# A change to a kernel

A Trainium2 kernel in raw Bass. Each change is traced through the code before it is run; then its result is given, and at the end why.

## The inputs

From the reference program:

~~~python
kernel_name = 'mk_flamingo_gated_d4_seqx_r8_96be85'
~~~

The reference program's inputs, by name, type and shape:

~~~text
x: float32 [4, 256, 256]
ctx_1024: float32 [4, 256, 128]
g_xattn: float32 [4]
g_ffn: float32 [4]
L0_xattn_Wq: float32 [128, 128]
L0_xattn_bq: float32 [128]
L0_xattn_Wk: float32 [128, 128]
L0_xattn_bk: float32 [128]
L0_ffn_gate_w: float32 [64, 256]
L0_ffn_w_gate: float32 [64, 256, 128]
L0_ffn_w_up: float32 [64, 256, 128]
L0_ffn_w_down: float32 [64, 128, 256]
L1_xattn_in_proj_w: float32 [256, 128]
L1_xattn_conv_w: float32 [256, 4]
L1_xattn_conv_b: float32 [256]
L1_xattn_x_proj_w: float32 [40, 256]
L1_xattn_dt_proj_w: float32 [256, 8]
L1_xattn_dt_proj_b: float32 [256]
L1_xattn_A_log: float32 [256, 16]
L1_xattn_D: float32 [256]
L1_ffn_A: float32 [64, 16, 256]
L1_ffn_B: float32 [64, 256, 16]
L1_ffn_W: float32 [256, 256]
L1_ffn_bias: float32 [256]
L2_xattn_Wq: float32 [256, 2048]
L2_xattn_Wk: float32 [128, 2048]
L2_xattn_Wv: float32 [128, 2048]
L2_xattn_Wo: float32 [2048, 256]
L2_xattn_gq: float32 [128]
L2_xattn_gk: float32 [128]
L2_ffn_Wr: float32 [8, 256]
L2_ffn_Wg: float32 [8, 176, 256]
L2_ffn_Wu: float32 [8, 176, 256]
L2_ffn_Wd: float32 [8, 256, 176]
L2_ffn_Wsg: float32 [352, 256]
L2_ffn_Wsu: float32 [352, 256]
L2_ffn_Wsd: float32 [256, 352]
L3_xattn_in_proj_w: float32 [256, 128]
L3_xattn_conv_w: float32 [256, 1, 4]
L3_xattn_conv_b: float32 [256]
L3_xattn_x_proj_w: float32 [40, 256]
L3_xattn_dt_proj_w: float32 [256, 8]
L3_xattn_dt_proj_b: float32 [256]
L3_xattn_A_log: float32 [256, 16]
L3_xattn_D: float32 [256]
L3_ffn_gate_w: float32 [32, 256]
L3_ffn_Wg: float32 [32, 256, 96]
L3_ffn_Wu: float32 [32, 256, 96]
L3_ffn_Wd: float32 [32, 96, 256]
L3_ffn_cWg: float32 [16, 256, 128]
L3_ffn_cWu: float32 [16, 256, 128]
L3_ffn_cWd: float32 [16, 128, 256]
~~~

## The kernel

This version passes the check below. Parts that the changes do not touch are left out, as marked.

~~~python
from contextlib import ExitStack
import concourse.bass as bass
from concourse import mybir
F32 = mybir.dt.float32
BF16 = mybir.dt.bfloat16
I32 = mybir.dt.int32
U32 = mybir.dt.uint32
ALU = mybir.AluOpType
ACT = mybir.ActivationFunctionType
AX_X = mybir.AxisListType.X
ds = bass.ds
P = 128
B, S, D = 4, 256, 256
C = 128
T = B * S
NT = T // P
HD = D // P
TPB = S // P
HALF = 512
# ... lines 20 to 24 left out
class Link:
    def __init__(self, eng, sem):
        self.eng, self.sem, self.base, self.i, self.per, self.n = eng, sem, 0, None, 0, 0
    def enter(self, i, per):
        self.i, self.per, self.n = i, per, 0
    def leave(self, turns):
        assert self.n == self.per, (self.n, self.per)
        self.base += turns * self.per
        self.i = None
    def __call__(self, ins):
        ins.then_inc(self.sem, 1)
        if self.i is None:
            self.base += 1
            self.eng.wait_ge(self.sem, self.base)
        else:
            self.n += 1
            self.eng.wait_ge(self.sem, self.i * self.per + (self.base + self.n))
def flamingo_kernel(nc, A, out):
    with ExitStack() as ctx:
        def sb(name, shape, dt=F32):
            return ctx.enter_context(nc.sbuf_tensor(name, shape, dt))
# ... lines 46 to 48 left out
        bank = [ctx.enter_context(nc.psum_tensor(f"bank{i}", [P, HALF], F32)) for i in range(8)]
        x = sb("x", [P, NT, D])
        y = sb("y", [P, NT, D])
        yT = sb("yT", [P, HD, T])
        ctxT = sb("ctxT", [P, T])
# ... lines 54 to 62 left out
        def area(at, *shape):
            n = 1
            for k in shape:
                n *= k
            assert at + n <= ARENA, (at, n)
            v = arena[:, at:at + n]
            if len(shape) == 2:
                v = v.rearrange("p (a b) -> p a b", a=shape[0])
            elif len(shape) == 3:
                v = v.rearrange("p (a b c) -> p a b c", a=shape[0], b=shape[1])
            return v
# ... lines 74 to 97 left out
        def prep_sp(sp):
# ... lines 99 to 105 left out
            sp.dma_start(gates[:, 0, :], A["g_xattn"].rearrange("(a n) -> a n", a=1).to_broadcast([P, LAYERS])).then_inc(s_ld_g, 16)
            sp.dma_start(gates[:, 1, :], A["g_ffn"].rearrange("(a n) -> a n", a=1).to_broadcast([P, LAYERS])).then_inc(s_ld_g, 16)
            ssm_loads_sp(sp)
        def prep_pool(pool):
            link = pool_link
            link(nc.gpsimd.memset(ident[:, :], 0.0))
            nc.gpsimd.affine_select(out=ident[:, :], in_=ident[:, :], compare_op=ALU.not_equal, fill=1.0, base=0,
                                    pattern=[[-1, P]], channel_multiplier=1).then_inc(s_const, 1)
            nc.gpsimd.memset(minus_half[:, :], -0.5).then_inc(s_const, 1)
        def prep_pe(pe, first, last_group):
            if first == 0:
                pe.wait_ge(s_const, 2)
            for n in range(first, last_group):
                blocks, dst = prep_groups[n]
# ... lines 120 to 137 left out
        def prep_act(act, first, last_group):
            for n in range(first, last_group):
                blocks, dst = prep_groups[n]
                act.wait_ge(s_prep_t, n + 1)
                nc.scalar.copy(dst, bank[n % 2][0:dst.shape[0], 0:dst.shape[1]]).then_inc(s_prep, 1)
# ... lines 143 to 151 left out
        def norm_stats(dve, tiles, updated, count):
            dve.wait_ge(updated, count)
            for i in tiles:
                last = nc.vector.bn_stats(stats[:, i, :], x[:, i, :])
            dve_link(last)
            for j in sorted({i // 2 for i in tiles if i % 2}):
# ... lines 158 to 162 left out
        def norm_dve(dve, k):
            for j in range(NT // 2):
                dve.wait_ge(s_rstd, NT // 2 * k + j + 1)
                for i in (2 * j, 2 * j + 1):
                    nc.vector.tensor_scalar(y[:, i, :], x[:, i, :], moments[:, i, 0:1], rstd[:, i:i + 1],
                                            ALU.subtract, ALU.mult).then_inc(s_y, 1)
# ... lines 169 to 190 left out
        def centered_dve(dve, rows):
# ... lines 192 to 194 left out
            nc.vector.tensor_scalar(rows, rows, moments[0:n, 0, 0:1], None, ALU.subtract).then_inc(s_center[0], 1)
# ... lines 196 to 222 left out
        DI, DS, DR, DC = 256, 16, 8, 4
        HC = DI // P
        NB = 4
        GB = DS // NB
        GROUPS = B * GB * HC
        PAD = 4 + S
        bc_rows = nc.dram_tensor("bc_rows", [2, B, 2 * DS, S], F32, kind="Internal").ap()
        ssm_y = sb("ssm_y", [P, 2, B, HC, S])
        at = SSM_AT
        ssm_delta = area(at, HC, T); at += HC * T
        ssm_du = area(at, HC, T); at += HC * T
# ... lines 234 to 243 left out
        ssm_v = area(at, HC, T); at += HC * T
        ssm_u = area(at, HC, T); at += HC * T
        ssm_lin = area(at, HC, T); at += HC * T
        ssm_e = area(at, HC, T); at += HC * T
# ... lines 248 to 259 left out
        x_dbl = sb("x_dbl", [DR + 2 * DS, T])
# ... lines 261 to 272 left out
        s_ssm_B = [sem(f"s_ssm_B{r}") for r in range(2)]
        s_ssm_C = [sem(f"s_ssm_C{r}") for r in range(2)]
# ... lines 275 to 295 left out
        def ssm_loads_sp(sp):
            for m, name in enumerate(SSM):
# ... lines 298 to 307 left out
                for dst, src in loads:
                    sp.dma_start(dst, src).then_inc(s_ld_ssm, 16)
# ... lines 310 to 380 left out
        def ssm_dt_act(act, m, c):
            nc.scalar.activation(ssm_y[:, m, :, c, :], ssm_u[:, c, :].rearrange("p (b l) -> p b l", b=B), ACT.Copy,
                                 scale=ssm_par[:, 2, m, c:c + 1])
            for h in range(2):
                cols = slice(h * HALF, (h + 1) * HALF)
# ... lines 386 to 389 left out
                act_link(nc.scalar.activation(ssm_e[:, c, cols], ssm_e[:, c, cols], ACT.Exp, scale=-1.0))
                nc.scalar.activation(ssm_delta[:, c, cols], ssm_e[:, c, cols], ACT.Copy, bias=2.0).then_inc(s_sp_e, 1)
# ... lines 392 to 417 left out
        def ssm_dt_part(dve, m, c, part):
# ... lines 419 to 423 left out
            if part < 2:
                cols = slice(part * HALF, (part + 1) * HALF)
# ... lines 426 to 441 left out
        def ssm_load_sp(sp, m, b, g):
            n = m * B * GB + b * GB + g
# ... lines 444 to 450 left out
        def ssm_row_sp(sp, m, b, g, k):
            dst, sems = ((ssm_B, s_ssm_B), (ssm_C, s_ssm_C))[k]
            src = bc_rows[m][ds(b, 1), k * DS + g * NB:k * DS + (g + 1) * NB, :].rearrange("a n l -> a (n l)")
            sp.dma_start(dst[:, g % 2, :], src.to_broadcast([P, NB * S])).then_inc(sems[g % 2], 16)
        def ssm_act(act, m, b, j):
            g, c = j // HC, j % HC
            q = m * GROUPS + b * GB * HC + j
# ... lines 458 to 463 left out
            for n in range(NB):
                last = nc.scalar.activation(ssm_decay[:, j % 2, n * S + 1:(n + 1) * S], ssm_delta[:, c, ds(b * S + 1, S - 1)],
                                            ACT.Exp, scale=ssm_A[:, m, c, NB * g + n:NB * g + n + 1])
            last.then_inc(s_ssm_decay, 1)
        def ssm_in_product(dve, m, b, j):
            g, c = j // HC, j % HC
            q = m * GROUPS + b * GB * HC + j
            turns = (m * B + b) * (GB // 2) + g // 2
            dve.wait_ge(s_ssm_B[g % 2], turns * 16 + 16)
            if not (isinstance(b, int) and m == 0 and b == 0 and j < 1):
                dve.wait_ge(s_ssm_h, q)
            nc.vector.tensor_tensor(ssm_in.rearrange("p (n l) -> p n l", n=NB),
                                    ssm_B[:, g % 2, :].rearrange("p (n l) -> p n l", n=NB),
                                    ssm_du[:, c, ds(b * S, S)].unsqueeze(1).to_broadcast([P, NB, S]),
                                    ALU.mult).then_inc(s_ssm_in, 1)
        def ssm_scan(dve, m, b, j):
            q = m * GROUPS + b * GB * HC + j
# ... lines 481 to 493 left out
        def ssm_hC(eng, ops, m, b, j):
            g = j // HC
            q = m * GROUPS + b * GB * HC + j
            turns = (m * B + b) * (GB // 2) + g // 2
            eng.wait_ge(s_ssm_h, q + 1)
            eng.wait_ge(s_ssm_C[g % 2], turns * 16 + 16)
            if not (isinstance(b, int) and b == 0 and j < 2):
                eng.wait_ge((s_ssm_sum, s_ssm_red)[m], b * GB * HC + (j - 1))
            ops.tensor_tensor(ssm_hC_buf[:, j % 2, :], ssm_h[:, j % 2, :], ssm_C[:, g % 2, :], ALU.mult).then_inc(s_ssm_hC, 1)
        def ssm_pe(pe, m, b, j):
            g, c = j // HC, j % HC
            q = m * GROUPS + b * GB * HC + j
# ... lines 506 to 508 left out
            for n in range(NB):
                last = nc.tensor.matmul(bank[6 + c][:, 0:S], ident[:, :], ssm_hC_buf[:, j % 2, n * S:(n + 1) * S],
                                        start=(g == 0 and n == 0), stop=(g == GB - 1 and n == NB - 1))
            last.then_inc(s_ssm_sum, 1)
        def ssm_out_pool(pool, m, b, j):
            c = j % HC
            q = b * GB * HC + j
# ... lines 516 to 526 left out
            else:
                pool.wait_ge(s_ssm_red, q - 1)
                add(acc, acc, parts[0], ALU.add).then_inc(s_ssm_some[0], 1)
                after(pool, s_ssm_some, b * (GB - 1) * HC + (j - HC + 1))
                add(acc, acc, parts[1], ALU.add).then_inc(s_ssm_red, 1)
        def ssm_out_dve(dve, m, b):
            for c in range(HC):
                dve.wait_ge(s_ssm_red, b * GB * HC + (GB - 1) * HC + c + 1)
                row = ssm_y[:, m, ds(b, 1), c, :].rearrange("p a l -> p (a l)")
                nc.vector.tensor_tensor(row, row, ssm_acc[:, c, :], ALU.add).then_inc(s_ssm_red_y, 1)
        def ssm_sum_dve(dve, m, b):
            dve.wait_ge(s_ssm_sum, m * GROUPS + (b + 1) * GB * HC)
# ... lines 539 to 545 left out
        s_z_x = sem("s_z_x")
# ... lines 547 to 551 left out
        def gated_dve(dve, m, k):
# ... lines 553 to 558 left out
            for b in range(B + 1):
# ... lines 560 to 563 left out
                if b:
                    dve.wait_ge(s_z_t, m * B + b)
                    rows = x[:, TPB * (b - 1):TPB * b, :].rearrange("p a n -> p (a n)")
                    nc.vector.scalar_tensor_tensor(out=rows, in0=bank[b % 2][:, :], scalar=tanh_g[:, 0, 2 * m + 1:2 * m + 2],
                                                   in1=rows, op0=ALU.mult, op1=ALU.add).then_inc(s_z_x, 1)
                    norm_stats(dve, range(TPB * (b - 1), TPB * b), s_z_x, m * B + b)
        def gated_pe(pe, m, turned=None):
            for b in range(B):
                pe.wait_ge(s_z_prod, m * B + b + 1)
                if b >= 2:
                    pe.wait_ge(s_z_x, m * B + b - 1)
# ... lines 575 to 581 left out
        att_q = area(0, T)
        att_k = area(T, T)
        att_e = area(2 * T, 2, TPB, S)
        att_T = area(2 * T + 2 * TPB * S, 2, TPB, S)
# ... lines 586 to 598 left out
        def l0x_pe(pe):
# ... lines 600 to 611 left out
            logits = pair_logits(bank[2], E0, gwT)
# ... lines 613 to 661 left out
        def l0x_act(act):
            for w in range(2):
                for h in range(2):
                    act.wait_ge(s_l0_qkp, 2 * w + h + 1)
                    dst = (att_q, att_k)[w][:, h * HALF:(h + 1) * HALF]
                    nc.scalar.activation(dst, bank[2 + 2 * w + h][:, :], ACT.Identity,
# ... lines 668 to 725 left out
            dve.wait_ge(s_l0_out, b + 1)
            if b == 0:
                dve.wait_ge(s_gate, 1)
            rows = x[:, TPB * b:TPB * (b + 1), :].rearrange("p a b -> p (a b)")
            nc.vector.scalar_tensor_tensor(out=rows, in0=bank[b % 2][:, :], scalar=tanh_g[:, 0, 0:1], in1=rows,
                                           op0=ALU.mult, op1=ALU.add).then_inc(s_l0_x, 1)
            norm_stats(dve, range(TPB * b, TPB * (b + 1)), s_l0_x, b + 1)
        E0, K0, CAP, F0 = 64, 8, 128, 128
        PAIRS = E0 // 2
        RING, WRING, TURN = 4, 8, 8
# ... lines 736 to 742 stand in the diff
        f0_eq = area(at, K0, E0); at += K0 * E0
        F0_W = at
        assert F0_W == F0_W_AT
        f0_wg = area(at, RING, 2, D); at += RING * 2 * D
        f0_wu = area(at, RING, 2, D); at += RING * 2 * D
        f0_wd = area(at, RING, 2, D); at += RING * 2 * D
        f0_xg = area(at, RING, 2, D); at += RING * 2 * D
        f0_xgT = area(at, 2, 2 * D); at += 2 * 2 * D
        f0_sg = area(at, 2, 2 * P); at += 2 * 2 * P
        f0_hT = area(at, 2, 2 * P); at += 2 * 2 * P
# ... lines 753 to 755 left out
        f0_more = area(F0_W, SUMS - 1, NT * D)
# ... lines 757 to 759 left out
        r_oc = arena[:, r_at:r_at + 2 * K0 * CAP].rearrange("p (r k c) -> p r k c", r=2, k=K0)
        r_eq = arena[:, r_at + 2 * K0 * CAP:r_at + 2 * K0 * (CAP + E0)].rearrange("p (r k e) -> p r k e", r=2, k=K0)
        f0_mask = sb("f0_mask", [P, NT, E0], BF16)
        tri = sb("tri", [P, P], BF16)
        ones_b = sb("ones_b", [P, P], BF16)
        iota_e = sb("iota_e", [P, E0])
        iota_c = sb("iota_c", [P, CAP])
        token_1 = sb("token_1", [P, NT])
        slots = sb("slots", [P, E0], I32)
# ... lines 769 to 771 left out
        slot_w = sb("slot_w", [P, E0])
        put = sb("put", [P, E0], I32)
        slot_none = sb("slot_none", [P, E0])
        none_row = sb("none_row", [P, 1])
# ... lines 776 to 798 left out
        s_f0_xgT = sem("s_f0_xgT")
        s_f0_gu = sem("s_f0_gu")
        s_f0_sg = sem("s_f0_sg")
        s_f0_h = sem("s_f0_h")
        s_f0_act = sem("s_f0_act")
        s_f0_d = sem("s_f0_d")
        s_f0_ye = sem("s_f0_ye")
        s_f0_sum = [sem(f"s_f0_sum{a}") for a in range(SUMS)]
        def f0_added(eng, m):
            eng.wait_ge(s_f0_sum[m % SUMS], 16 * (m // SUMS + 1))
# ... lines 809 to 815 stand in the diff
        todo = [w for c in range(HC) for w in f0_work[c]] + [("group", q // TURN, q % TURN) for q in range(GROUPS)]
        cost = [(6.5, 6.9, 3.7)[w[2]] if w[0] == "dt" else 4.75 for w in todo]
        share, spent, f0_work = sum(cost) / PAIRS, 0.0, [[] for n in range(PAIRS)]
        for n in range(PAIRS):
            while todo and (spent + cost[0] / 2 <= share * (n + 1) or n == PAIRS - 1):
                if f0_work[n] and todo[0][0] == "group" and todo[0][2] == 0 and n < PAIRS - 1:
                    break
                f0_work[n].append(todo.pop(0))
                spent += cost.pop(0)
        f0_groups = [[w[1:] for w in work if w[0] == "group"] for work in f0_work]
        START = min(n for n in range(PAIRS) if f0_groups[n])
        def f0_const_pool(pool):
            nc.gpsimd.memset(f0_zero, 0.0).then_inc(s_f0_zero, 1)
            nc.gpsimd.iota(none_row[:, :], [[1, 1]], base=T + 1, channel_multiplier=1, allow_small_or_imprecise_dtypes=True)
            pool_link(nc.gpsimd.memset(tri[:, :], 1.0))
            nc.gpsimd.affine_select(out=tri[:, :], in_=tri[:, :], compare_op=ALU.is_gt, fill=0.0, base=0,
                                    pattern=[[1, P]], channel_multiplier=-1)
# ... lines 833 to 838 stand in the diff
            def load(n):
                for m, name in enumerate(("L0_ffn_w_gate", "L0_ffn_w_up", "L0_ffn_w_down")):
                    if m < 2:
                        src = A[name].rearrange("e (p h) f -> p e (h f)", h=HD)
                    else:
                        src = A[name].rearrange("e f d -> f e d")
                    sp.dma_start(f0_weight(m, n), src[:, ds(2 * n, 2), :]).then_inc(s_f0_w[n % WRING], 16)
            return load
# ... lines 847 to 855 stand in the diff
                load(n)
            sp.wait_ge(s_l0_x, B)
            sp.dma_start(f0_sums[0][0:T, :].rearrange("(i p) d -> p i d", p=P), x[:, :, :]).then_inc(s_f0_init, 16)
            sp.wait_ge(s_y, 2 * NT)
            sp.dma_start(y_rows.rearrange("(i p) d -> p i d", p=P), y[:, :, :]).then_inc(s_f0_yrows, 16)
            for h in range(HD):
                sp.dma_start(l1_Brows.rearrange("p h (a r) -> p h a r", r=R1)[:, h, :, :],
                             A["L1_ffn_B"].rearrange("a (h p) r -> p h a r", p=P)[:, h, :, :]).then_inc(s_l1_ld, 16)
            sp.dma_start(l1_bias[:, :], A["L1_ffn_bias"].rearrange("(a n) -> a n", a=1).to_broadcast([P, D])).then_inc(s_l1_ld, 16)
            sp.wait_ge(s_f0_init, 16)
# ... lines 866 to 874 left out
            for n in range(PAIRS):
# ... lines 876 to 889 left out
                for b, j in f0_groups[n]:
                    g = b * GB + j // HC + 2
                    if j % HC == HC - 1 and g < B * GB:
                        ssm_load_sp(sp, 0, g // GB, g % GB)
            for m in range(E0 - SUMS, E0):
                f0_added(sp, m)
            sp.wait_ge(s_f0_d, PAIRS)
            for b in range(B):
                tiles = slice(TPB * b, TPB * (b + 1))
                for a, rows in enumerate(f0_sums[0:2]):
                    dst = x if a == 0 else f0_more[:, a - 1, :].rearrange("p (i d) -> p i d", d=D)
                    sp.dma_start(dst[:, tiles, :], rows[0:T, :].rearrange("(i p) d -> p i d", p=P)[:, tiles, :]
                                 ).then_inc(s_f0_more[b], 16)
        def f0_pool(pool):
            pool.wait_ge(s_f0_slots, 1)
            pool.wait_ge(s_f0_yrows, 16)
            def gather(n):
                if n >= RING:
                    pool.wait_ge(s_f0_T, n - RING + 1)
                for e in range(2):
                    nc.gpsimd.indirect_dma_start(
                        out=f0_xg[:, n % RING, e, :], out_offset=None, in_=y_rows,
                        in_offset=bass.IndirectOffsetOnAxis(ap=slots[:, 2 * n + e:2 * n + e + 1], axis=0),
                        oob_is_err=True).then_inc(s_f0_xg[n % RING], 16)
            def scatter(n):
                pool.wait_ge(s_f0_ye, n + 1)
                if n == 0:
                    pool.wait_ge(s_f0_clear, 16 * CLEARS)
                    pool.wait_ge(s_f0_init, 16)
                for e in range(2):
                    m = 2 * n + e
                    if m >= SUMS:
                        f0_added(pool, m - SUMS)
                    nc.gpsimd.indirect_dma_start(
                        out=f0_sums[m % SUMS], out_offset=bass.IndirectOffsetOnAxis(ap=put[:, m:m + 1], axis=0),
                        in_=f0_ye[:, n % RING, e * D:(e + 1) * D], in_offset=None, oob_is_err=True, compute_op=ALU.add).then_inc(s_f0_sum[m % SUMS], 16)
# ... lines 926 to 931 left out
        def f0_pe(pe):
            pe.wait_ge(s_f0_mask, 1)
            pe.wait_ge(s_f0_const, 1)
            for i in range(NT):
                for j in range(i + 1):
                    last = nc.tensor.matmul(bank[3][:, i * E0:(i + 1) * E0], tri[:, :] if j == i else ones_b[:, :],
                                            f0_mask[:, j, :], start=(j == 0), stop=(j == i))
            last.then_inc(s_f0_rank, 1)
            for i in range(NT):
# ... lines 941 to 946 left out
                for k in range(K0):
                    last = nc.tensor.matmul(bank[2][:, 0:2 * E0], r_oc[:, i % 2, k, :], r_rhs[:, i % 2, k, :],
# ... lines 949 to 1000 left out
        def f0_act_eng(act):
            act.wait_ge(s_f0_top, 1)
            for i in range(NT):
                last = nc.scalar.activation(f0_prob[:, i, :], bank[2][:, i * E0:(i + 1) * E0], ACT.Exp,
                                            bias=f0_top[:, i:i + 1], scale=rstd[:, i:i + 1], accum_out=f0_sum[:, i:i + 1])
# ... lines 1006 to 1008 left out
            for i in range(NT):
# ... lines 1010 to 1014 left out
                nc.scalar.activation(r_rhs[:, i % 2, :, 0:E0], r_eq[:, i % 2, :, :], ACT.Copy, scale=token_1[:, i:i + 1])
                for k in range(K0):
                    last = nc.scalar.activation(r_rhs[:, i % 2, k, E0:2 * E0], r_eq[:, i % 2, k, :], ACT.Copy,
                                                scale=f0_w[:, i, k:k + 1])
# ... lines 1019 to 1024 left out
            def silu(n, r, m):
# ... lines 1026 to 1028 left out
                nc.scalar.activation(f0_sg[:, m, :], bank[2 + m][:, 0:2 * P], ACT.Tanh,
                                     scale=0.5).then_inc(s_f0_sg, 1)
            def evict(n, r, m):
# ... lines 1032 to 1035 left out
                for e in range(2):
                    last = nc.scalar.activation(f0_ye[:, r, e * D:(e + 1) * D], bank[4 + m][:, e * D:(e + 1) * D], ACT.Copy,
                                                scale=slot_w[:, 2 * n + e:2 * n + e + 1])
                last.then_inc(s_f0_ye, 1)
            act.wait_ge(s_f0_clear, 16 * CLEARS)
# ... lines 1041 to 1054 left out
        def f0_more_act(act):
            for m in range(E0 - SUMS, E0):
                f0_added(act, m)
            for b in range(B):
                tiles = slice(TPB * b, TPB * (b + 1))
                more = f0_more[:, SUMS - 2, :].rearrange("p (i d) -> p i d", d=D)
                rows = f0_sums[SUMS - 1][0:T, :].rearrange("(i p) d -> p i d", p=P)
                nc.scalar.dma_start(more[:, tiles, :], rows[:, tiles, :]).then_inc(s_f0_more[b], 16)
        def f0_dve(dve):
# ... lines 1064 to 1073 left out
            dve_link(nc.vector.tensor_tensor(f0_prob[:, :, :], f0_prob[:, :, :],
                                             f0_sum[:, :].unsqueeze(2).to_broadcast([P, NT, E0]), ALU.mult))
# ... lines 1076 to 1088 left out
            dve.wait_ge(s_f0_clear, 16 * CLEARS)
            for i in range(NT):
                if i >= 2:
                    dve.wait_ge(s_f0_rhs, i - 1)
                nc.vector.tensor_tensor(r_eq[:, i % 2, :, :], iota_e[:, :].unsqueeze(1).to_broadcast([P, K0, E0]),
                                        f0_if[:, i, :].unsqueeze(2).to_broadcast([P, K0, E0]),
                                        ALU.is_equal).then_inc(s_f0_eq, 1)
                dve.wait_ge(s_f0_eq, i + 1)
                dve_link(nc.vector.tensor_tensor(
                    prod, r_eq[:, i % 2, :, :], bank[3][:, i * E0:(i + 1) * E0].unsqueeze(1).to_broadcast([P, K0, E0]),
# ... lines 1099 to 1102 left out
                nc.vector.tensor_tensor(r_oc[:, i % 2, :, :], iota_c[:, :].unsqueeze(1).to_broadcast([P, K0, CAP]),
                                        f0_pos[:, i, :].unsqueeze(2).to_broadcast([P, K0, CAP]),
                                        ALU.is_equal).then_inc(s_f0_oc, 1)
            dve.wait_ge(s_f0_place, NT)
            dve_link(nc.vector.tensor_scalar(slots[:, :], bank[2][:, 0:E0], 1.0, 0.0, ALU.subtract, ALU.max))
            dve.sem_inc(s_f0_slots, 1)
            dve.wait_ge(s_f0_const, 1)
            dve_link(nc.vector.tensor_scalar(slot_none[:, :], bank[2][:, 0:E0], 0.0, none_row[:, 0:1], ALU.is_equal, ALU.mult))
            nc.vector.scalar_tensor_tensor(out=put[:, :], in0=bank[2][:, 0:E0], scalar=-1.0, in1=slot_none[:, :],
                                           op0=ALU.add, op1=ALU.add)
            dve_link(nc.vector.tensor_scalar(slot_w[:, :], bank[2][:, E0:2 * E0], tanh_g[:, 1, 0:1], None, ALU.mult))
# ... lines 1114 to 1125 left out
            for n in range(PAIRS):
                mult(n, n % RING, n % 2)
                for kind, b, j in f0_work[n]:
                    if kind == "dt":
# ... lines 1130 to 1136 left out
            for b in range(B):
                dve.wait_ge(s_f0_more[b], 16 * SUMS)
                rows = x[:, TPB * b:TPB * (b + 1), :].rearrange("p a n -> p (a n)")
                more = f0_more[:, :, TPB * b * D:TPB * (b + 1) * D]
                dve_link(nc.vector.tensor_tensor(rows, rows, more[:, 0, :], ALU.add))
                nc.vector.tensor_tensor(rows, rows, more[:, 1, :], ALU.add).then_inc(s_f0_x, 1)
# ... lines 1143 to 1189 left out
        def turn_pe(pe, groups, banks, written, copied, loads={}):
            for n, (blocks, dst) in enumerate(groups):
                if n in loads:
                    (loaded, base), count = loads[n]
                    pe.wait_ge(loaded, base + count)
# ... lines 1195 to 1202 left out
        def turn_act(act, groups, banks, written, copied):
            for n, (blocks, dst) in enumerate(groups):
                act.wait_ge(written[0], written[1] + n + 1)
                nc.scalar.copy(dst, bank[banks[n % 2]][0:dst.shape[0], 0:dst.shape[1]]).then_inc(copied[0], 1)
# ... lines 1207 to 1209 left out
        def l1_prep_act(act):
            for n, (blocks, dst) in enumerate(l1_groups):
                act.wait_ge(s_l1_pt, n + 1)
                scaled = 4 <= n < 8
                nc.scalar.activation(dst, bank[(2, 3)[n % 2]][0:dst.shape[0], 0:dst.shape[1]], ACT.Copy,
                                     scale=1.0 / (K1 * K1) if scaled else 1.0).then_inc(s_l1_prep, 1)
        def l1_pe(pe):
# ... lines 1217 to 1231 left out
            for i in range(NT):
                dst = bank[i % 2][:, 0:D]
                if i >= 2:
                    pe.wait_ge(s_l1_x, i - 1)
                for h in range(HD):
                    nc.tensor.matmul(dst, yT[:, h, i * P:(i + 1) * P], l1_WT[:, h, :], start=(h == 0), stop=False)
# ... lines 1238 to 1247 left out
                for c in range(CH):
                    last = nc.tensor.matmul(dst, l1_PT[:, i % 2, c * P:(c + 1) * P], l1_BT[:, c, :],
# ... lines 1250 to 1270 left out
        def l1_dve(dve):
            V = nc.vector
            dve.wait_ge(s_z_x, B)
            norm_dve(dve, 3)
            def choose(i):
# ... lines 1276 to 1283 left out
                for q in range(2):
                    half = A1 // 2
                    last = V.tensor_tensor(l1_mv[:, q * HALF:(q + 1) * HALF].rearrange("p (a r) -> p a r", r=R1),
                                           bank[2 + 2 * (i % 2) + q][:, :].rearrange("p (a r) -> p a r", r=R1),
                                           l1_mask[:, i % 2, q * half:(q + 1) * half].unsqueeze(2).to_broadcast([P, half, R1]),
# ... lines 1289 to 1309 left out
        def l1_pool(pool):
# ... lines 1311 to 1313 left out
            pool_link(nc.gpsimd.tensor_tensor(l1_bias[:, :], l1_bias[:, :], tanh_g[:, 1, 1:2].to_broadcast([P, D]), ALU.mult))
            pool.wait_ge(s_y, 4 * NT)
            nc.gpsimd.tensor_tensor(x[:, :, :], x[:, :, :], l1_bias[:, :].unsqueeze(1).to_broadcast([P, NT, D]),
                                    ALU.add).then_inc(s_ones, 1)
            for i in range(NT):
# ... lines 1319 to 1323 left out
                nc.gpsimd.tensor_tensor(l1_P[:, i % 2, :].rearrange("p (a r) -> p a r", r=R1),
                                        l1_mask[:, i % 2, :].unsqueeze(2).to_broadcast([P, A1, R1]),
                                        l1_v[:, i % 2, :].unsqueeze(1).to_broadcast([P, A1, R1]),
# ... lines 1327 to 1337 left out
        x_kT = area(at, 2, T); at += 2 * T
        x_qT = area(at, 2, T); at += 2 * T
        x_qsq = area(at, T); at += T
# ... lines 1341 to 1376 left out
        def x_group(h):
            return divmod(h, GB * HC)
# ... lines 1379 to 1550 left out
        def x_act(act):
# ... lines 1552 to 1576 left out
            def wv_wo_copy(g, r):
                act.wait_ge(s_x_M, g + 1)
                after(act, s_x_wo, 4 * g - 4)
                nc.scalar.activation(x_M[:, r, :], bank[1][:, 0:D], ACT.Copy,
                                     scale=tanh_g[:, 0, 2:3]).then_inc(s_x_Mc[0], 1)
            def keys_turn_copy(g, r):
                if isinstance(g, int) and g == 0:
                    act.wait_ge(s_x_gqk, 1)
                for n in range(2):
                    act.wait_ge(s_x_kt, 2 * g + n + 1)
                    after(act, s_x_S, 4 * g - 4)
                    nc.scalar.activation(x_kT[:, r, n * HALF:(n + 1) * HALF], bank[n][:, :], ACT.Copy,
                                         scale=x_gqk[:, 0:1]).then_inc(s_x_kTc, 1)
# ... lines 1590 to 1615 left out
            def step(i, k, b, first=False):
# ... lines 1617 to 1621 left out
                for t in range(TPB):
                    last = nc.scalar.activation(x_P[:, b % 2, t * S:(t + 1) * S], bank[4 + b % 2][:, t * S:(t + 1) * S], ACT.Exp,
                                                bias=x_nb[:, b % 2, t:t + 1], scale=x_rq[:, k % 2, TPB * b + t:TPB * b + t + 1],
# ... lines 1625 to 1720 left out
        def x_pool(pool):
            def krms(g, r):
# ... lines 1723 to 1727 left out
                nc.gpsimd.tensor_tensor(rows, rows, x_rk[:, :].unsqueeze(2).to_broadcast([P, NT, P]),
# ... lines 1729 to 1750 left out
        g_wbc = area(at, 3, T); at += 3 * T
# ... lines 1752 to 1763 left out
        g_wT = ssm_y[0:E2, 0, :, :, :].rearrange(
            "p b c l -> p (b c l)")[:, 0:T]
        w_rows = nc.dram_tensor("w_rows", [E2, T], F32, kind="Internal").ap()
        def wait(eng, signal, value):
            eng.wait_ge(signal[0], signal[1] + value)
# ... lines 1769 to 1803 left out
        def g_load_sp(sp, k):
# ... lines 1805 to 1807 left out
            for w, kind in enumerate("gu"):
                if c < RC:
                    src = A["L2_ffn_W" + kind].rearrange("e f d -> (e f) d")[c * P:(c + 1) * P, :]
                else:
                    src = A["L2_ffn_Ws" + kind][(c - RC) * P:(c - RC) * P + rows, :]
# ... lines 1813 to 1846 left out
        def g_group(q):
            return divmod(q, GB * HC)
        def g_sp(sp):
# ... lines 1850 to 1862 left out
            def rows_load(m):
                r = m % 3
                for p0, p1, e in g_spans_of(m):
                    sp.dma_start(g_wbc[p0:p1, r, :], w_rows[e:e + 1, :].to_broadcast([p1 - p0, T])
# ... lines 1867 to 1948 left out
        def g_dve(dve):
# ... lines 1950 to 1955 left out
            V.tensor_tensor(g_p[:, :, :], logits, g_top[:, :].unsqueeze(2).to_broadcast([P, NT, E2]),
                            ALU.subtract).then_inc(s_g_top[0], 1)
# ... lines 1958 to 1961 left out
            dve_link(V.tensor_tensor(g_p[:, :, :], g_p[:, :, :], g_sum[:, :].unsqueeze(2).to_broadcast([P, NT, E2]), ALU.mult))
# ... lines 1963 to 1969 left out
            for i in range(NT):
                last = V.tensor_tensor(g_eq[:, i, :, :], iota_e[:, 0:E2].unsqueeze(1).to_broadcast([P, K2, E2]),
                                       g_idxf[:, i, 0:K2].unsqueeze(2).to_broadcast([P, K2, E2]), ALU.is_equal)
# ... lines 1973 to 2010 left out
            add(1)
        E3, F3, K3, GROUP3 = 32, 96, 4, 2
        E3S, F3S, SMALL = E3 // GROUP3, 128, 0.05
        TILES = T * K3 // P + E3
        RUN = (T * K3 - E3) // P + E3
        assert TILES == E0 and F3S == P and RUN < TILES
        at = 0
        e_w = arena[:, at:at + E3 * HD * 2 * F3].rearrange(
            "p (e h n) -> p e h n", e=E3, h=HD); at += E3 * HD * 2 * F3
        e_cw = arena[:, at:at + E3S * HD * 2 * F3S].rearrange("p (e h n) -> p e h n", e=E3S, h=HD); at += E3S * HD * 2 * F3S
# ... lines 2021 to 2027 stand in the diff
        e_xgT = scan_y[:, 4 * D:8 * D].rearrange("p (r n) -> p r n", r=4)
        e_sg = scan_y[:, 8 * D:10 * D].rearrange("p (r n) -> p r n", r=2)
        e_h = scan_y[:, 10 * D:12 * D].rearrange("p (r n) -> p r n", r=2)
        e_hT = scan_y[:, 12 * D:14 * D].rearrange("p (r n) -> p r n", r=2)
        e_ye = ctxT[:, :].rearrange("p (r n) -> p r n", r=4)
        e_eq = yT[:, 0, :].rearrange("p (i k e) -> p i k e", i=NT, k=K3)
        e_eq2 = yT[:, 1, :].rearrange("p (i k e) -> p i k e", i=NT, k=K3)
        e_cmp = yT[:, :, :].rearrange("p h n -> p (h n)").rearrange("p (t e) -> p t e", e=E3)
        e_mask = f0_mask[:, :, 0:E3]
        e_p = sb("e_p", [P, NT, E3])
# ... lines 2038 to 2041 left out
        e_wk = sb("e_wk", [P, NT, K3])
        e_wsum = sb("e_wsum", [P, NT])
        e_locf = sb("e_locf", [P, NT, K3])
        e_loc = sb("e_loc", [P, NT, K3], I32)
        e_low = sb("e_low", [P, NT, K3], I32)
        e_tot = sb("e_tot", [P, E3])
        e_ge = sb("e_ge", [P, E3, NT])
        e_tiles = sb("e_tiles", [P, E3])
        e_cum = sb("e_cum", [P, E3])
        e_tabm = e_sig[:, 0, :]
        e_tabc = e_wsum[:, 0:1]
        e_base = sb("e_base", [P, E3])
        e_tab = sb("e_tab", [1, TILES], I32)
        s_e_new = sem("s_e_new")
        s_e_tab_ready = sem("s_e_tab")
        s_center, s_e_tab = (s_e_tab_ready, 0), (s_e_tab_ready, 2)
        s_e_pad = sem("s_e_pad")
# ... lines 2059 to 2065 stand in the diff
        e_oc = scan_y[:, 0:2 * K3 * P].rearrange("p (r k c) -> p r k c", r=2, k=K3)
        e_ot = scan_y[:, 4 * D:4 * D + 2 * K3 * E0].rearrange("p (r k t) -> p r k t", r=2, k=K3)
        e_rhs = scan_y[:, 6 * D:6 * D + 4 * K3 * E0].rearrange("p (r k t) -> p r k t", r=2, k=K3)
        s_e_xg = [(s, 2 * 16 * PAIRS // RING) for s in s_f0_xg] + [(sem(f"s_e_xg{r}"), 0) for r in range(4, XR)]
        s_e_T, s_e_xgT, s_e_gu, s_e_sg, s_e_mul, s_e_Ht, s_e_d, s_e_ye = (
            (s, PAIRS) for s in (s_f0_T, s_f0_xgT, s_f0_gu, s_f0_sg, s_f0_h, s_f0_act, s_f0_d, s_f0_ye))
# ... lines 2072 to 2079 stand in the diff
            for w, kind in enumerate("gu"):
                src = A["L3_ffn_" + name + kind].rearrange("e (h p) i -> p h e i", p=P)
                for h in range(HD):
                    sp.dma_start(dst[:, first:last, h, w * n:(w + 1) * n], src[:, h, first:last, :]).then_inc(s_e_ld[0], 16)
        def e_early_sp(sp):
            sp.wait_ge(s_ssm_red_y, B * HC)
            sp.dma_start(e_wd[0:F3, :, :], A["L3_ffn_Wd"].rearrange("e i n -> i e n")).then_inc(s_e_ld[0], 16)
            sp.dma_start(e_cwd, A["L3_ffn_cWd"].rearrange("e i n -> i e n")).then_inc(s_e_ld[0], 16)
            e_load_sp(sp, e_cw, F3S, "cW", E_EARLY, E3S)
        def e_sp(sp):
# ... lines 2090 to 2119 stand in the diff
                    if t >= XR:
                        wait(pool, s_e_T, t - XR + 1)
                    nc.gpsimd.indirect_dma_start(
                        out=e_xg[:, t % XR, :], out_offset=None, in_=y_rows,
                        in_offset=bass.IndirectOffsetOnAxis(ap=slots[:, t:t + 1], axis=0),
                        oob_is_err=True).then_inc(s_e_xg[t % XR][0], 16)
                if t >= LATE:
                    scatter(t - LATE)
        def e_route_pe(pe):
            logits = pair_logits(bank[2], E3, e_gwT)
            def rows_turn(b):
                pe.wait_ge(s_z_x, B + b + 1)
# ... lines 2132 to 2150 left out
            nc.tensor.matmul(bank[4][0:1, E3:E3 + TILES], e_tabc[0:TILES, :], ident[0:TILES, 0:TILES],
                             start=True, stop=True).then_inc(s_e_rank[0], 1)
            for i in range(NT):
                wait(pe, s_e_rhs, i + 1)
                wait(pe, s_e_oc, i + 1)
                for k in range(K3):
                    last = nc.tensor.matmul(bank[5][:, 0:2 * TILES], e_oc[:, i % 2, k, :], e_rhs[:, i % 2, k, :],
                                            start=(i == 0 and k == 0), stop=(i == NT - 1 and k == K3 - 1))
                last.then_inc(s_e_place[0], 1)
        def e_steps(eng, step):
            for k in range(XR):
                step(k, k, 0)
            with eng.Fori(1, TILES // XR - 1) as i:
                for k in range(XR):
                    step(i * XR + k, k, i)
            for t in range(TILES - XR, RUN + 2):
# ... lines 2167 to 2169 left out
        def e_pe(pe):
# ... lines 2171 to 2186 left out
            def gate_up(t, r, k):
# ... lines 2188 to 2192 left out
                for src, which, dst in ((e_w, e, to[:, :, 0:F3]), (e_cw, c, to[:, :, P:2 * P])):
                    for h in range(HD):
                        last = nc.tensor.matmul(dst, e_xgT[:, r, h * P:(h + 1) * P],
# ... lines 2196 to 2231 left out
                    down(t - 2, (k - 2) % 4, k - 2)
            e_steps(pe, step)
        def e_act(act):
            for b in range(B):
                rows_turn_act(act, b, 5, (3, 4))
            wait(act, s_e_top, 1)
            nc.scalar.activation(e_sig[:, :, :], e_pos[:, :, :], ACT.Exp, scale=-1.0).then_inc(s_e_exp[0], 1)
            act.wait_ge(s_e_new, 1)
            nc.scalar.activation(e_p[:, :, :], e_p[:, :, :], ACT.Exp).then_inc(s_e_exp[0], 1)
            for i in range(NT):
# ... lines 2242 to 2248 stand in the diff
                last.then_inc(s_e_rhs[0], 1)
            wait(act, s_e_ld, 16 * EL)
            flat = e_cwd.rearrange("p c n -> p (c n)")
            nc.scalar.mul(flat, flat, SMALL).then_inc(s_e_new, 1)
            def xgT_copy(t, r):
                wait(act, s_e_T, t + 1)
                if not (static(t) and t < 4):
                    wait(act, s_e_gu, t - 3)
                nc.scalar.copy(e_xgT[:, r, :], bank[r % 2][:, 0:2 * P]).then_inc(s_e_xgT[0], 1)
            def silu(t, r):
# ... lines 2259 to 2276 left out
        def e_dve(dve):
            V = nc.vector
            dve.wait_ge(s_z_x, 2 * B)
            norm_dve(dve, 7)
            wait(dve, s_e_logit, 1)
            V.tensor_tensor(e_pos[:, :, :], bank[2][:, 0:NT * E3].rearrange("p (i e) -> p i e", i=NT),
                            rstd[:, :].unsqueeze(2).to_broadcast([P, NT, E3]), ALU.mult).then_inc(s_e_top[0], 1)
            wait(dve, s_e_top, 1)
            dve_link(V.tensor_reduce(e_top[:, :], e_pos[:, :, :], AX_X, ALU.max))
            V.tensor_tensor(e_p[:, :, :], e_pos[:, :, :], e_top[:, :].unsqueeze(2).to_broadcast([P, NT, E3]),
                            ALU.subtract).then_inc(s_e_new, 1)
# ... lines 2288 to 2297 left out
            dve_link(V.tensor_tensor(e_eq, iota_e[:, 0:E3].unsqueeze(1).unsqueeze(1).to_broadcast([P, NT, K3, E3]),
                                     g_idxf[:, :, 0:K3].unsqueeze(3).to_broadcast([P, NT, K3, E3]), ALU.is_equal))
# ... lines 2300 to 2303 left out
            dve_link(V.tensor_tensor(e_eq2, e_eq, e_p[:, :, :].unsqueeze(2).to_broadcast([P, NT, K3, E3]), ALU.mult))
# ... lines 2305 to 2307 left out
            dve_link(V.scalar_tensor_tensor(out=e_wk[:, :, :], in0=e_wk[:, :, :], scalar=tanh_g[:, 1, 3:4],
                                            in1=e_wsum[:, :].unsqueeze(2).to_broadcast([P, NT, K3]), op0=ALU.mult, op1=ALU.mult))
            wait(dve, s_e_rank, 1)
            dve_link(V.tensor_scalar(e_tot[:, :], bank[4][:, 0:E3], 1.0 / P, None, ALU.mult))
            dve_link(V.tensor_tensor(e_ge[:, :, :], e_tot[:, :].unsqueeze(2).to_broadcast([P, E3, NT]),
                                     iota_e[:, 0:NT].unsqueeze(1).to_broadcast([P, E3, NT]), ALU.is_gt))
# ... lines 2314 to 2316 left out
            dve_link(V.tensor_scalar(e_tabm[:, :], e_cum[:, :], token_1[:, 0:1], None, ALU.is_lt))
            V.tensor_reduce(e_tabc[:, :], e_tabm[:, :], AX_X, ALU.add).then_inc(s_e_mask[0], 1)
            dve_link(V.tensor_tensor(e_base[:, :], e_cum[:, :], e_tiles[:, :], ALU.subtract))
            dve_link(V.tensor_scalar(e_base[:, :], e_base[:, :], float(P), None, ALU.mult))
            dve_link(V.tensor_tensor(e_pos[:, :, :], bank[3][:, 0:NT * E3].rearrange("p (i e) -> p i e", i=NT),
                                     e_base[:, :].unsqueeze(1).to_broadcast([P, NT, E3]), ALU.add))
            dve_link(V.tensor_tensor(e_eq2, e_eq, e_pos[:, :, :].unsqueeze(2).to_broadcast([P, NT, K3, E3]), ALU.mult))
            dve_link(V.tensor_reduce(e_locf[:, :, :], e_eq2, AX_X, ALU.add))
            dve_link(V.tensor_copy(e_loc[:, :, :], e_locf[:, :, :]))
            dve_link(V.tensor_scalar(e_low[:, :, :], e_loc[:, :, :], P - 1, None, ALU.bitwise_and))
            dve_link(V.tensor_scalar(e_loc[:, :, :], e_loc[:, :, :], P.bit_length() - 1, None, ALU.logical_shift_right))
            V.tensor_copy(e_lowf[:, :, :], e_low[:, :, :])
            dve_link(V.tensor_copy(e_hif[:, :, :], e_loc[:, :, :]))
            for b in (2, 3):
                last = V.memset(bank[b][:, :].rearrange("p (w n) -> p w n", w=2)[:, :, F3:P], 0.0)
            last.then_inc(s_e_pad, 1)
            for i in range(NT):
                if i >= 2:
                    wait(dve, s_e_rhs, i - 1)
# ... lines 2336 to 2349 stand in the diff
            dve.sem_inc(s_e_slots[0], 1)
            def mult(t, r):
                wait(dve, s_e_sg, t + 1)
                if not (static(t) and t < 2):
                    wait(dve, s_e_Ht, t - 1)
                V.tensor_tensor(e_h[:, r % 2, :], e_sg[:, r % 2, :], bank[2 + r % 2][:, 2 * P:4 * P], ALU.mult).then_inc(s_e_mul[0], 1)
            def evict(t, r, turns):
                wait(dve, s_e_d, t + 1)
                if not (static(t) and t < 4):
                    wait(dve, s_e_st[r], turns * 16)
                V.tensor_scalar(e_ye[:, r, :], bank[6 + r % 2][:, 0:D], slot_w[:, ds(t, 1)], None, ALU.mult).then_inc(s_e_ye[0], 1)
            def step(t, k, turns):
                if not (static(t) and t >= RUN):
                    mult(t, k % 4)
# ... lines 2364 to 2381 stand in the diff
        def _(sp):
            prep_sp(sp)
            f0_sp(sp)
            ssm_bc_sp(sp, 1)
            x_sp(sp)
            g_sp(sp)
            e_sp(sp)
            store_sp(sp)
        @block.gpsimd
        def _(pool):
# ... lines 2392 to 2450 left out
def kernel(**inputs):
# ... lines 2452 to 2457 left out
    for name in inputs:
        a = _np.ascontiguousarray(inputs[name])
        arrays[f"in_{name}_dram"] = a
        args[name] = nc.dram_tensor(f"in_{name}_dram", a.shape, _mybir.dt.from_np(a.dtype), kind="ExternalInput").ap()
    outs = []
    for i, (shape, dtype) in enumerate(_OUTS):
        dt = _mybir.dt.from_np(_np.dtype(dtype))
        outs.append(nc.dram_tensor(f"out_{i}_dram", shape, dt, kind="ExternalOutput").ap())
# ... lines 2466 to 2468 left out
~~~

## The check

Each version is built for the chip and then run in the instruction-level simulator with its race detector on. The run must end, and the outputs must be finite and agree with the reference within bounds. A version can fail by a data race, a semaphore race, a deadlock, NaN or inf, wrong values, a read of memory that it has not written, or a refusal by the build. The simulator fills memory that was never written with NaN and refuses most reads of bytes that still belong to an earlier tile. The race detector takes semaphore waits and drains, with what follows from them, as order. Queue order serves between TensorE's matmuls and transposes, except in the row-tile case below; on another engine it does not order a compute instruction's write after an earlier compute instruction's read, whatever the distance. It also counts as data races, when nothing orders them, two engines on one PSUM bank and 32-partition quadrant, reads included; two matmuls from different row tiles of one tiling mode into one bank and quadrant; and two Pool instructions in which different Q7 cores both read or both write the same 16 partitions, the cores being counted from each operand's start partition. A wait on an engine's compute instruction covers its earlier compute instructions. Most reads of SBUF or PSUM bytes last written under another tensor's name are refused, padding included.

## Change 1, to the kernel above

~~~diff
--- before.py
+++ after.py
@@ -736,7 +736,7 @@
         y_rows = nc.dram_tensor("y_rows", [T, D], F32, kind="Internal").ap()
         SUMS = 3
         f0_sums = [nc.dram_tensor(f"f0_sums{e}", [T + CAP, D], F32, kind="Internal").ap() for e in range(SUMS)]
-        e_sums = [nc.dram_tensor(f"e_sums{e}", [T + CAP, D], F32, kind="Internal").ap() for e in range(2)]
+        e_rows = nc.dram_tensor("e_rows", [4 * T + E0 * CAP, D], F32, kind="Internal").ap()
         at = 0
         f0_prob = area(at, NT, E0); at += NT * E0
         f0_left = area(at, NT, E0); at += NT * E0
@@ -809,7 +809,7 @@
         s_f0_zero = sem("s_f0_zero")
         s_f0_init = sem("s_f0_init")
         s_f0_clear = sem("s_f0_clear")
-        CLEARS = 8
+        CLEARS = 5
         s_f0_more = [sem(f"s_f0_more{b}") for b in range(B)]
         s_f0_x = sem("s_f0_x")
         f0_work = [[("dt", c, part) for part in range(3)] for c in range(HC)]
@@ -833,6 +833,9 @@
             nc.gpsimd.memset(ones_b[:, :], 1.0)
             nc.gpsimd.iota(iota_e[:, :], [[1, E0]], base=0, channel_multiplier=0, allow_small_or_imprecise_dtypes=True)
             nc.gpsimd.iota(iota_c[:, :], [[1, CAP]], base=0, channel_multiplier=0, allow_small_or_imprecise_dtypes=True)
+            nc.gpsimd.iota(e_tok[:, :, :], [[P * K3, NT], [1, K3]], base=1, channel_multiplier=K3,
+                           allow_small_or_imprecise_dtypes=True)
+            nc.gpsimd.iota(e_none[:, :], [[P, TILES]], base=K3 * T + 1, channel_multiplier=1, allow_small_or_imprecise_dtypes=True)
             nc.gpsimd.iota(token_1[:, :], [[P, NT]], base=1, channel_multiplier=1,
                            allow_small_or_imprecise_dtypes=True).then_inc(s_f0_const, 1)
         def f0_weights_sp(sp):
@@ -847,9 +850,9 @@
         def f0_sp(sp):
             load = f0_weights_sp(sp)
             sp.wait_ge(s_f0_zero, 1)
-            for rows in f0_sums[1:] + e_sums[1:]:
+            for rows in f0_sums[1:]:
                 sp.dma_start(rows[0:T, :].rearrange("(i p) d -> p i d", p=P), f0_zero).then_inc(s_f0_clear, 16)
-            for rows in f0_sums + e_sums:
+            for rows in f0_sums:
                 sp.dma_start(rows[T:T + CAP, :], f0_zero[:, 0, :]).then_inc(s_f0_clear, 16)
             sp.wait_ge(s_l0_out, B)
             for n in range(RING):
@@ -2021,7 +2024,7 @@
         e_wd = area(at, E3, D); at += E3 * D
         e_cwd = area(at, E3S, D); at += E3S * D
         assert at <= ARENA
-        e_more = area(0, NT, D)
+        e_more = area(0, NT, K3, D)
         XR = 8
         e_xg = y
         scan_y = ssm_y[:, :, :, :, :].rearrange("p m b c l -> p (m b c l)")
@@ -2059,7 +2062,6 @@
         s_e_logit, s_e_top, s_e_exp, s_e_mask, s_e_rank = (
             (s, 1) for s in (s_f0_logit, s_f0_top, s_f0_exp, s_f0_mask, s_f0_rank))
         s_e_yrows, s_e_slots = (s_f0_yrows, 16), (s_f0_slots, 2)
-        s_e_init = (s_f0_init, 16)
         s_e_ot, s_e_rhs, s_e_oc, s_e_place = (s_f0_eq, NT), (s_f0_rhs, NT), (s_f0_oc, NT), (s_f0_place, NT)
         e_lowf = sb("e_lowf", [P, NT, K3])
         e_hif = sb("e_hif", [P, NT, K3])
@@ -2072,8 +2074,10 @@
         s_e_hTc = (s_x_O, H * B)
         s_e_st = [(sem(f"s_e_st{r}"), 0) for r in range(4)]
         s_e_ld = (s_x_w[0], 16 * H // 2)
-        s_e_more = [(s, 16 * SUMS) for s in s_f0_more]
+        s_e_back = [(s, 16 * SUMS) for s in s_f0_more] + [(s, 16 * B * GB) for s in s_ssm_B + s_ssm_C]
         s_e_x = (s_f0_x, B)
+        e_tok = sb("e_tok", [P, NT, K3])
+        e_none = sb("e_none", [P, TILES])
         EL = 14
         E_EARLY = -(-(SSM_AT - E3 * HD * 2 * F3) // (HD * 2 * F3S))
         def e_load_sp(sp, dst, n, name, first, last):
@@ -2090,30 +2094,22 @@
             wait(sp, s_g_x, 4)
             e_load_sp(sp, e_w, F3, "W", 0, E3)
             e_load_sp(sp, e_cw, F3S, "cW", 0, E_EARLY)
-            sp.wait_ge(s_z_x, 2 * B)
-            sp.dma_start(e_sums[0][0:T, :].rearrange("(i p) d -> p i d", p=P), x[:, :, :]).then_inc(s_e_init[0], 16)
             sp.wait_ge(s_y, 8 * NT)
             sp.dma_start(y_rows.rearrange("(i p) d -> p i d", p=P), y[:, :, :]).then_inc(s_e_yrows[0], 16)
             for r in range(4):
                 wait(sp, s_e_st[r], 16 * len(range(r, RUN, 4)))
-            for b in range(B):
-                tiles = slice(TPB * b, TPB * (b + 1))
-                for dst, rows in ((x, e_sums[0]), (e_more, e_sums[1])):
-                    sp.dma_start(dst[:, tiles, :], rows[0:T, :].rearrange("(i p) d -> p i d", p=P)[:, tiles, :]
-                                 ).then_inc(s_e_more[b][0], 16)
+            for i in range(NT):
+                sp.dma_start(e_more[:, i, :, :], e_rows[i * P * K3:(i + 1) * P * K3, :].rearrange("(p k) d -> p k d", k=K3)
+                             ).then_inc(s_e_back[i][0], 16)
         def e_pool(pool):
             norm_pool(pool, 7)
             wait(pool, s_e_slots, 1)
             wait(pool, s_e_yrows, 16)
             def scatter(t):
                 wait(pool, s_e_ye, t + 1)
-                if t >= 2:
-                    wait(pool, s_e_st[(t - 2) % 4], 16 * ((t - 2) // 4 + 1))
-                if t == 0:
-                    wait(pool, s_e_init, 16)
                 nc.gpsimd.indirect_dma_start(
-                    out=e_sums[t % 2], out_offset=bass.IndirectOffsetOnAxis(ap=put[:, t:t + 1], axis=0),
-                    in_=e_ye[:, t % 4, :], in_offset=None, oob_is_err=True, compute_op=ALU.add).then_inc(s_e_st[t % 4][0], 16)
+                    out=e_rows, out_offset=bass.IndirectOffsetOnAxis(ap=put[:, t:t + 1], axis=0),
+                    in_=e_ye[:, t % 4, :], in_offset=None, oob_is_err=True).then_inc(s_e_st[t % 4][0], 16)
             LATE = XR + 3
             for t in range(RUN + LATE):
                 if t < RUN:
@@ -2242,7 +2238,6 @@
                 wait(act, s_e_ot, i + 1)
                 if i >= 2:
                     wait(act, s_e_place, i - 1)
-                nc.scalar.activation(e_rhs[:, i % 2, :, 0:TILES], e_ot[:, i % 2, :, :], ACT.Copy, scale=token_1[:, i:i + 1])
                 for k in range(K3):
                     last = nc.scalar.activation(e_rhs[:, i % 2, k, TILES:2 * TILES], e_ot[:, i % 2, k, :], ACT.Copy,
                                                 scale=e_wk[:, i, k:k + 1])
@@ -2336,14 +2331,19 @@
                     wait(dve, s_e_place, i - 1)
                 V.tensor_tensor(e_ot[:, i % 2, :, :], iota_e[:, 0:TILES].unsqueeze(1).to_broadcast([P, K3, TILES]),
                                 e_hif[:, i, :].unsqueeze(2).to_broadcast([P, K3, TILES]), ALU.is_equal).then_inc(s_e_ot[0], 1)
+                wait(dve, s_e_ot, i + 1)
+                V.tensor_tensor(e_rhs[:, i % 2, :, 0:TILES], e_ot[:, i % 2, :, :],
+                                e_tok[:, i, :].unsqueeze(2).to_broadcast([P, K3, TILES]), ALU.mult)
                 V.tensor_tensor(e_oc[:, i % 2, :, :], iota_c[:, :].unsqueeze(1).to_broadcast([P, K3, P]),
                                 e_lowf[:, i, :].unsqueeze(2).to_broadcast([P, K3, P]), ALU.is_equal).then_inc(s_e_oc[0], 1)
             wait(dve, s_e_rank, 2)
             V.tensor_scalar(e_tab[:, :], bank[4][0:1, E3:E3 + TILES], float(E3 - 1), None, ALU.min).then_inc(s_e_tab[0], 1)
             wait(dve, s_e_place, NT)
-            dve_link(V.tensor_scalar(slots[:, :], bank[5][:, 0:TILES], 1.0, 0.0, ALU.subtract, ALU.max))
+            dve_link(V.tensor_scalar(put[:, :], bank[5][:, 0:TILES], 1.0, 0.0, ALU.subtract, ALU.max))
+            dve_link(V.tensor_scalar(slots[:, :], put[:, :], K3.bit_length() - 1, None, ALU.logical_shift_right))
             dve.sem_inc(s_e_slots[0], 1)
-            dve_link(V.tensor_scalar(slot_none[:, :], bank[5][:, 0:TILES], 0.0, none_row[:, 0:1], ALU.is_equal, ALU.mult))
+            dve_link(V.scalar_tensor_tensor(out=slot_none[:, :], in0=bank[5][:, 0:TILES], scalar=0.0, in1=e_none[:, :],
+                                            op0=ALU.is_equal, op1=ALU.mult))
             V.scalar_tensor_tensor(out=put[:, :], in0=bank[5][:, 0:TILES], scalar=-1.0, in1=slot_none[:, :],
                                    op0=ALU.add, op1=ALU.add)
             dve_link(V.tensor_copy(slot_w[:, :], bank[5][:, TILES:2 * TILES]))
@@ -2364,18 +2364,19 @@
                 if not (static(t) and t < 2):
                     evict(t - 2, (k - 2) % 4, turns * (XR // 4) + (k - 2) // 4)
             e_steps(dve, step)
-            for b in range(B):
-                wait(dve, s_e_more[b], 32)
-                rows = x[:, TPB * b:TPB * (b + 1), :].rearrange("p a n -> p (a n)")
-                more = e_more[:, TPB * b:TPB * (b + 1), :].rearrange("p a n -> p (a n)")
-                V.tensor_tensor(rows, rows, more, ALU.add).then_inc(s_e_x[0], 1)
+            for i in range(NT):
+                wait(dve, s_e_back[i], 16)
+                four = e_more[:, i, :, :]
+                dve_link(V.tensor_tensor(four[:, 0:2, :], four[:, 0:2, :], four[:, 2:4, :], ALU.add))
+                dve_link(V.tensor_tensor(four[:, 0, :], four[:, 0, :], four[:, 1, :], ALU.add))
+                V.tensor_tensor(x[:, i, :], x[:, i, :], four[:, 0, :], ALU.add).then_inc(s_e_x[0], 1)
         s_out = sem("s_out")
         def store_sp(sp):
             rows = out.rearrange("b (h p) d -> p (b h) d", p=P)
-            for b in range(B):
-                wait(sp, s_e_x, b + 1)
-                sp.dma_start(rows[:, TPB * b:TPB * (b + 1), :], x[:, TPB * b:TPB * (b + 1), :]).then_inc(s_out, 16)
-            sp.wait_ge(s_out, 16 * B)
+            for i in range(NT):
+                wait(sp, s_e_x, i + 1)
+                sp.dma_start(rows[:, i, :], x[:, i, :]).then_inc(s_out, 16)
+            sp.wait_ge(s_out, 16 * NT)
         dve_link, pool_link, act_link = Link(nc.vector, s_dve), Link(nc.gpsimd, s_pool), Link(nc.scalar, s_act)
         block = ctx.enter_context(nc.Block())
         @block.sync
~~~

### Trace

1. Hunks in order.
- `e_sums` (two DRAM tensors) becomes `e_rows`, `4 * T + E0 * CAP` rows.
- `CLEARS` goes from 8 to 5.
- `f0_const_pool`: Pool iotas into `e_tok` and `e_none`, before the `token_1` iota.
- `f0_sp`: the clears of `e_sums` go.
- `e_more` becomes `area(0, NT, K3, D)`.
- `s_e_init` goes.
- `s_e_back` replaces `s_e_more`, eight semaphores; new `e_tok` and `e_none`.
- `e_sp`: the copy of x to DRAM goes; eight read-back DMAs.
- `scatter`: two waits and the accumulate go.
- ACT: the `token_1` product into `e_rhs` goes.
- DVE: it gets that product; slots are made by a shift; `put` uses `e_none`.
- The tail sums four rows per tile; the store runs per tile.

2. Clears. `f0_sums[1:]` gives 2 DMAs and `f0_sums` gives 3, so 5 increments of 16 make 80, and every printed waiter uses `16 * CLEARS`. The count agrees.

3. Constants. `e_tok` = 1 + 512i + k + 4p, which is 4·token + k + 1 with token = 128i + p. `e_none` = 4097 + 128t + p. Both functions run inside the block, after `e_tok = sb(...)` has been reached in the enclosing body, so the closure names exist. The writes precede the `token_1` iota, whose `then_inc(s_f0_const, 1)` covers them; `f0_dve` has `dve.wait_ge(s_f0_const, 1)` long before `e_dve`. All iotas start at partition 0, so each Q7 core writes only its own 16 partitions. The growth is 128 + 256 bytes per partition; the total cannot be formed from the printed lines.

4. Does PE read the first half of `e_rhs` before DVE has written it? The new multiply carries no increment, but the next DVE instruction writes `e_oc` and increments `s_e_oc`. PE has `wait(pe, s_e_oc, i + 1)`, which covers the earlier multiply. The ACT half, columns 64..127 of each k, is disjoint and waits through `s_e_rhs`.

5. Read after write on DVE: `e_ot` is written with an increment of `s_e_ot`, and the added `wait(dve, s_e_ot, i + 1)` stands before the multiply. The Trainium skill's Vector engine page says that the pipeline drain does not make such a read safe, and here a semaphore does it. At i = 0 the value is NT + 1 = 9, at i = 7 it is 16; only DVE raises it in this stage.

6. Write after read on DVE. At i = 2, `e_ot[0]` and `e_rhs[0]` are rewritten. DVE waits `s_e_rhs` 1 (ACT has read `e_ot`) and `s_e_place` 1. PE raised place 1 after waiting for `s_e_oc` 1, which covers DVE's own multiply at i = 0. At i = 7 the place wait is 6, that is tile 5, the former user of slot 1. All reads are ordered.

7. First DVE write of `e_rhs`: columns 6D..10D of `ssm_y`. The printed earlier readers and writers there belong to the SSM and gated stages. The gated products pass through `s_z_prod` to PE, then `s_z_t` to DVE, and DVE waits `s_z_x` 2B at the start of `e_dve`. `g_wT` uses only columns 0..1023, that is 0..4D. Other users of the region, if any, are in left-out lines. The tensor name is the same.

8. Routing numbers. The one-hot FP32 matmul leaves one nonzero, at most 4096, exact in float32. `put` = max(v − 1, 0) into int32; the shift by `K3.bit_length() - 1` = 2 gives the token. Both are linked by `dve_link`. An empty slot gives token 0, in bounds. `put` is then rewritten after the linked shift and after the linked `slot_none`, so its former read is ordered. Values: v − 1 in 0..4095, or 4096 + 128t + p for empties, at most 4096 + 8064 + 127 = 12287 against 12288 rows. `scalar_tensor_tensor` has one PSUM input and one SBUF input, which is legal for VectorE.

9. Is `put` finished when scatter reads it? `scatter` waits `s_e_ye, t + 1`; evict 0 runs on DVE after the linked `slot_w`, so it covers `put`. The old f0 scatters' reads of `put` ended before the `f0_added` waits and `s_f0_more`, which DVE waited on.

10. Scatters without the t − 2 wait. Up to four plain writes may be in flight on `e_rows`. Each (token, k) has one slot, and empties have distinct rows, so destinations never coincide; the unique-index rule of the Trainium skill's DMA page is kept. Whether the detector follows actual rows or the whole tensor is not shown; by bytes there is no common access. Each `s_e_st[t % 4]` has one DMA in flight, since evict t + 4 waits for scatter t: t = 4 at k = 6 gives turns 1, value 16; t = 6 at k = 0, i = 1 gives 2 − 1 = 1, value 16. Waits only left Pool, so no new cycle arises.

11. Are all 4096 rows written before the read? Tiles needed are at most (4096 − 32)//128 + 32 = 63 = `RUN`, and 63 scatters run. `sp` waits 16·16 for r = 0..2 and 16·15 for r = 3 before the first load. Row i·512 + 4p + k lands at `e_more[p, i, k]`, which matches `e_tok`.

12. `e_more` covers 8·4·256 = 8192 arena elements, inside `e_w` (32·2·192 = 12288). PE reads `e_w` in `gate_up`, before `down` of the same tile; evict waits `s_e_d`, scatter waits `s_e_ye`, `sp` waits all scatters. The last weight read is ordered before the load.

13. Reused semaphores. `s_f0_more`: two DMAs from SP and one from ACT per b, 48 = `16 * SUMS`. `s_ssm_B[r]` and `s_ssm_C[r]`: two layers, four b, two g per parity, 16 increments, 256 = `16 * B * GB`; the last consumer value is 15·16 + 16 = 256. The bases agree as far as printed lines go; a further user in a left-out line is not visible. 4 + 2 + 2 = 8 entries serve i = 0..7, one DMA each, wait base + 16.

14. x is no longer sent to DRAM and back. Its last printed writer is `gated_dve`, on DVE. The PE turn of rows reads x before `s_e_logit`, and norm reads lie before `s_y` and the gathers, all upstream of the tail. So writing x there is ordered, provided no left-out line uses x as scratch.

15. Tail. The first add writes rows 0..1 from 2..3, linked; the second adds row 1 into row 0, linked; the third adds into x and increments `s_e_x`, base B = 4, to 12. Store i waits 4 + i + 1, and `(b h)` = 2b + h = i. `s_out` ends at 16·8. In-place operands coincide exactly, which does not shift them.

16. Removed waits: `s_z_x` on SP guarded only the x copy, `s_e_init` the accumulates onto that copy. The y rows still wait `s_y` 8·NT and the gathers wait `s_e_yrows`.

17. Forecast: no fault follows from the printed lines. The riskiest access is the set of concurrent scatters on `e_rows`, closed by the unique `put` values and by SP's waits on all four `s_e_st`; after it come the reused SSM semaphore bases, which count to 256. A pass is expected, with a data race report as the main alternative.

Verdict before the run: it passes the check (chance of passing: 80 in 100).

### Result

The version passed the check.

## Why change 1 passed

A near version failed with a semaphore race:

~~~text
SemaphoreRace: DVE (I-8171) waits for semaphore $193 s_f0_more0 >= 64, which can be met by SP (I-588) (incremented it to 64) and also by SP (I-589) (incremented it to 80): on hardware the wait may pass after either.
~~~

From that version to this one:

~~~diff
--- before.py
+++ after.py
@@ -2075,5 +2075,5 @@
         s_e_st = [(sem(f"s_e_st{r}"), 0) for r in range(4)]
         s_e_ld = (s_x_w[0], 16 * H // 2)
-        s_e_more = [(s, 16 * SUMS) for s in s_f0_more]
+        s_e_back = [(s, 16 * SUMS) for s in s_f0_more] + [(s, 16 * B * GB) for s in s_ssm_B + s_ssm_C]
         s_e_x = (s_f0_x, B)
         e_tok = sb("e_tok", [P, NT, K3])
@@ -2101,5 +2101,5 @@
             for i in range(NT):
                 sp.dma_start(e_more[:, i, :, :], e_rows[i * P * K3:(i + 1) * P * K3, :].rearrange("(p k) d -> p k d", k=K3)
-                             ).then_inc(s_e_more[i // TPB][0], 16)
+                             ).then_inc(s_e_back[i][0], 16)
         def e_pool(pool):
             norm_pool(pool, 7)
@@ -2366,5 +2366,5 @@
             e_steps(dve, step)
             for i in range(NT):
-                wait(dve, s_e_more[i // TPB], 16 * (i % TPB + 1))
+                wait(dve, s_e_back[i], 16)
                 four = e_more[:, i, :, :]
                 dve_link(V.tensor_tensor(four[:, 0:2, :], four[:, 0:2, :], four[:, 2:4, :], ALU.add))
~~~

The easiest place to break is the read-back. DVE now sums each of eight tiles as soon as that tile lands, while all eight loads may be in flight. The line `s_e_back = [(s, 16 * SUMS) for s in s_f0_more] + [(s, 16 * B * GB) for s in s_ssm_B + s_ssm_C]` gives each load its own semaphore: 4 + 2 + 2 = 8. Bases are 48 (three f0 loads per b) and 256 (16 row loads), and each `wait(dve, s_e_back[i], 16)` needs the full count of its one DMA.

The near version put tiles 0 and 1 on `s_f0_more0`, through `s_e_more[i // TPB]`. Its first wait is 48 + 16 = 64. The message says that I-588 (to 64) and I-589 (to 80) can each meet it; likely these are the two loads.

The deciding rule is in the message and in the Trainium skill's DMA page: with two DMAs in flight on one semaphore, early engine completions of the second can fill the count while the first is incomplete. On a chip the near version could add stale rows (not run).

The older kernel also put two loads on each semaphore, but `wait(dve, s_e_more[b], 32)` asked for their total, which neither can meet alone.

The trace in hindsight. The forecast was right. Step 13 decided it: "one DMA each, wait base + 16", with bases 48 and 256, which recount correctly.

Step 17 ranks the concurrent scatters first; the near run shows that the shared read-back semaphore was the live hazard, and step 13 had closed that.

The pass settles for the simulator the doubt in step 10 over the detector and `e_rows`: no race is reported. It also removes the doubt in step 13 about a further user of the reused semaphores, and in step 14 about x as scratch. Steps 7, 12, 13 and 14 rest partly on left-out lines, and steps 7, 13 and 14 say so.

To carry over. When a change makes a consumer wait per DMA instead of for a group's total, check that no two DMAs in flight share a semaphore on which it waits for a partial count, and recount the base of each semaphore reused for this.
